# A change to a kernel

A Trainium2 kernel in raw Bass. Each change is traced through the code before it is run; then its result is given, and at the end why.

## The inputs

The reference program's inputs, by name, type and shape:

~~~text
x: float32 [3125, 256]
src: int32 [100000]
dst: int32 [100000]
edge_attr_128: float32 [100000, 128]
edge_weight: float32 [100000]
edge_weight_n2: float32 [100000]
L0_gnn_W1: float32 [256, 256]
L0_gnn_W2: float32 [256, 256]
L1_gnn_Wn: float32 [256, 256]
L1_gnn_bn: float32 [256]
L1_gnn_We: float32 [256, 128]
L1_gnn_be: float32 [256]
L1_gnn_attn: float32 [1, 1, 256]
L2_gnn_gamma: float32 [256]
L2_gnn_beta: float32 [256]
L2_gnn_W_in: float32 [256, 256]
L2_gnn_b_in: float32 [256]
L2_gnn_W_out: float32 [256, 256]
L2_gnn_b_out: float32 [256]
L2_gnn_W_x2i: float32 [512, 512]
L2_gnn_b_x2i: float32 [512]
L2_gnn_W_h2h: float32 [256, 512]
L3_gnn_W_conv: float32 [256, 128]
L3_gnn_b_conv: float32 [128]
L3_gnn_W_lin: float32 [128, 64]
L3_gnn_b_lin: float32 [64]
L3_gnn_W_dec1: float32 [64, 128]
L3_gnn_b_dec1: float32 [128]
L3_gnn_W_dec2: float32 [128, 256]
L3_gnn_b_dec2: float32 [256]
~~~

## The kernel

This version passes the check below. Parts that the changes do not touch are left out, as marked.

~~~python
import concourse.bass as bass
from concourse import mybir
from contextlib import ExitStack
fp32 = mybir.dt.float32
bf16 = mybir.dt.bfloat16
i32 = mybir.dt.int32
ALU = mybir.AluOpType
ACT = mybir.ActivationFunctionType
AX = mybir.AxisListType
ds = bass.ds
N = 3125
E = 100000
D = 256
DE = 128
P = 125
NB = N // P
EC = E // P
L = 128
BUCKETS = NB * NB
G = 8
RING = 4
NC = (E + BUCKETS * (L - 1)) // L + (G - 1) * NB
NC = -(-NC // G) * G
NG = NC // G
NT = -(-NG // RING)
NGA = (NT + 1) * RING
NCA = NGA * G
F = 8
SRC, DST, WIN, WOUT, EDGE = range(5)
TS = 128
BIG = 1.0e30
MAGIC = 12582912.0
EPS = 1e-5
class Steps:
# ... lines 35 to 38 left out
    def sem(self, j):
        return self.sems[j % len(self.sems)]
# ... lines 41 to 43 left out
    def after(self, eng, i, j):
        eng.wait_ge(self.sem(j), (self._count(i, j) + 1) * self.amount)
    def freed(self, eng, i, j):
        eng.wait_ge(self.sem(j), self._count(i, j) * self.amount)
class Chain:
    def __init__(self, eng, sem, start=0):
        self.eng, self.sem, self.start, self.n = eng, sem, start, 0
    def __call__(self, ins):
        self.n += 1
        ins.then_inc(self.sem, 1)
        self.eng.wait_ge(self.sem, self.start + self.n)
class Scope:
# ... lines 56 to 59 left out
    def sb(self, name, shape, dt=fp32):
        return self.ctx.enter_context(self.nc.sbuf_tensor(f"{self.tag}_{name}", shape, dt))
    def ps(self, name, shape, dt=fp32):
        return self.ctx.enter_context(self.nc.psum_tensor(f"{self.tag}_{name}", shape, dt))
    def sem(self, name):
        self.sems.append(self.ctx.enter_context(self.nc.semaphore(f"{self.tag}_{name}")))
        return self.sems[-1]
    def registers(self, eng, name):
        if (eng, name) not in self.regs:
            self.regs[eng, name] = [self.ctx.enter_context(eng.register(f"{self.tag}_{name}{n}")) for n in range(G)]
        return self.regs[eng, name]
    def steps(self, name, slots=2, unroll=5, amount=1):
        return Steps([self.sem(f"{name}{s}") for s in range(slots)], unroll, amount)
# ... lines 73 to 78 left out
def phase_order(nc, k, src, dst, w_in, w_out, edge_attr, we, be, attn):
    ctx = ExitStack()
    with ctx:
# ... lines 82 to 96 left out
        with ExitStack() as inner:
# ... lines 98 to 110 left out
            grp = a.sb("grp", [NB, 1])
            g0 = a.sb("g0", [NB, 1])
# ... lines 113 to 122 left out
            loaded, consts, filled = a.sem("loaded"), a.sem("consts"), a.sem("filled")
            dve_chain, keyed, hot, turned = a.sem("dve_chain"), a.sem("keyed"), a.sem("hot"), a.sem("turned")
            copied, stored, counted, summed, m4ed = (a.sem(n) for n in ("copied", "stored", "counted", "summed", "m4ed"))
            grouped, prefixed, listed, rowed, packed = (a.sem(n) for n in ("grouped", "prefixed", "listed", "rowed", "packed"))
            spread, vdone = a.sem("spread"), a.sem("vdone")
            pool_chain = a.sem("pool_chain")
            with nc.Block() as block:
                @block.sync
                def _(sp):
# ... lines 132 to 144 left out
                    sp.wait_ge(copied, 2)
# ... lines 146 to 174 left out
                def _(dve):
# ... lines 176 to 179 left out
                    for t in range(2):
                        ins = v.tensor_scalar(attnb[:, t, :], k["ones"][:, :], attnc[:, t:t + 1], None, ALU.mult)
                    ins.then_inc(spread, 1)
                    for raw, blk, f in ((raws, sblk, SRC), (rawd, dblk, DST)):
                        chain(v.tensor_copy(node[:, :], raw[:, :]))
                        chain(v.tensor_scalar(tmp[:, :], node[:, :], -float(P // 2), 1.0 / P, ALU.add, ALU.mult))
                        chain(v.tensor_scalar(tmp[:, :], tmp[:, :], MAGIC, None, ALU.add))
                        chain(v.tensor_scalar(blk[:, :], tmp[:, :], -MAGIC, None, ALU.add))
                        chain(v.scalar_tensor_tensor(pay[:, :, f], blk[:, :], -float(P), node[:, :], ALU.mult, ALU.add))
                    v.scalar_tensor_tensor(key[:, :], dblk[:, :], float(NB), sblk[:, :], ALU.mult, ALU.add).then_inc(keyed, 1)
                    for blk, oh in ((sblk, ohs), (dblk, ohd)):
                        v.tensor_tensor(oh[:, :, :], blk[:, :].unsqueeze(2).to_broadcast([P, EC, NB]),
                                        io25[:, :].unsqueeze(1).to_broadcast([P, EC, NB]), ALU.is_equal).then_inc(hot, 1)
                    dve.wait_ge(counted, 1)
                    v.tensor_copy(m4[:, :], pM[0:4 * NB, 0:4 * NB]).then_inc(m4ed, 1)
                    dve.wait_ge(summed, 1)
                    chain(v.tensor_copy(tot[:, :], pK[0:NB, 0:NB]))
                    chain(v.tensor_scalar(nch[:, :], tot[:, :], (L - 1) / 2.0, 1.0 / L, ALU.add, ALU.mult))
                    chain(v.tensor_scalar(nch[:, :], nch[:, :], MAGIC, None, ALU.add))
                    chain(v.tensor_scalar(nch[:, :], nch[:, :], -MAGIC, None, ALU.add))
                    chain(v.tensor_tensor_scan(inc[:, :], one25[:, :], nch[:, :], 0.0, ALU.mult, ALU.add))
# ... lines 201 to 207 stand in the diff
                    chain(v.tensor_scalar(turns[:, :], turns[:, :], MAGIC, None, ALU.add))
                    chain(v.tensor_scalar(k["group_start"][0:1, 30:31], turns[:, :], -MAGIC, None, ALU.add))
                    chain(v.tensor_copy(g0[:, :], pK[0:NB, 256:257]))
                    chain(v.tensor_tensor(first[:, :], inc[:, :], nch[:, :], ALU.subtract))
                    chain(v.scalar_tensor_tensor(first[:, :], g0[:, :].to_broadcast([NB, NB]), float(G), first[:, :], ALU.mult, ALU.add))
                    chain(v.tensor_scalar(base[:, :], first[:, :], float(L), None, ALU.mult))
                    for q in range(NB):
                        chain(v.scalar_tensor_tensor(acc[:, :], ioc[:, :], first[:, q:q + 1], acc[:, :], ALU.is_ge, ALU.add))
                    dve.sem_inc(listed, 1)
                    dve.wait_ge(vdone, 1)
                    chain(v.tensor_copy(vrow[:, :], pK[0:P, 384:512]))
                    chain(v.tensor_copy(becol[:, :], pM[0:P, 256:257]))
                    for h in range(4):
                        w = NCA // 4
                        dve.wait_ge(rowed, h + 1)
                        chain(v.tensor_copy(row[:, h * w:(h + 1) * w], pR[0:1, (h % 2) * 512:(h % 2) * 512 + w]))
                        dve.sem_inc(packed, 1)
                    chain(v.tensor_scalar(row[:, :], row[:, :], -1.0, None, ALU.add))
                    chain(v.tensor_scalar(rq[:, :], row[:, :], -float(NB // 2), 1.0 / NB, ALU.add, ALU.mult))
# ... lines 227 to 233 left out
                def _(act):
# ... lines 235 to 237 left out
                    for t in range(2):
                        act.wait_ge(turned, t + 1)
                        nc.scalar.copy(keyt[:, t, :, :], pT[0:100, 8 * t:8 * t + 8, 0:P]).then_inc(copied, 1)
                @block.tensor
                def _(pe):
                    t_ = nc.tensor
# ... lines 244 to 269 left out
                    ins.then_inc(summed, 1)
                    pe.wait_ge(grouped, 1)
                    t_.matmul(pK[0:1, 128:128 + NB + 1], grp[:, :], ptri[:, 0:NB + 1], start=True, stop=True)
                    t_.matmul(pK[0:NB, 256:257], ptri[:, 0:NB], grp[:, :], start=True, stop=True).then_inc(prefixed, 1)
# ... lines 274 to 281 left out
        with ExitStack() as inner:
            b = Scope(nc, inner, "put")
            C = k["columns"]
            rows = b.sb("rows", [P, 2, C * P])
# ... lines 286 to 301 left out
            loaded = b.steps("loaded", 2, 2, 16)
# ... lines 303 to 308 left out
            counted, copied, cleared = b.sem("counted"), b.sem("copied"), b.sem("cleared")
            dve_chain, passed = b.sem("dve_chain"), b.sem("passed")
            slots = k["slots"].rearrange("l c f -> (l c) f")
            PER = 13
            with nc.Block() as block:
# ... lines 314 to 327 left out
                def _(dve):
# ... lines 329 to 332 left out
                    with dve.Fori(0, EC // C // 2) as i:
                        for h in range(2):
# ... lines 335 to 350 left out
                            dve.sem_inc(ranked.sem(h), 1)
# ... lines 352 to 364 left out
                            dve.sem_inc(placed.sem(h), 1)
                @block.scalar
                def _(act):
                    act.wait_ge(cleared, 2)
                    with act.Fori(0, EC // C // 2) as i:
                        for h in range(2):
                            g = 2 * i + h
                            looked.freed(act, i, h)
                            for j in range(C):
                                act.wait_ge(counted, g * C + j + 1)
                                nc.scalar.copy(pre[:, h, j, :], pK[0:NB, 0:NB]).then_inc(copied, 1)
                            sent.freed(act, i, h)
                            nc.scalar.copy(stage[h][:, :, 0:4], pay[:, ds(g * C, C), :]).then_inc(staged.sem(h), 1)
                @block.tensor
                def _(pe):
                    t_ = nc.tensor
                    t_.matmul(pK[0:NB, 0:NB], k["ident"][0:NB, 0:NB], base[:, :], start=True, stop=False,
                              skip_group_check=True).then_inc(counted, 1)
                    with pe.Fori(0, EC // C // 2) as i:
                        for h in range(2):
# ... lines 385 to 387 left out
                            for j in range(C):
                                pe.wait_ge(copied, g * C + j + 1)
# ... lines 390 to 395 left out
                def _(pool):
                    with pool.Fori(0, EC // C // 2) as i:
                        for h in range(2):
                            placed.after(pool, i, h)
                            staged.after(pool, i, h)
                            pool.sem_inc(passed, 1)
# ... lines 402 to 408 left out
class Norm:
    CHAINED = 5
    def __init__(self, s):
        self.stats, self.mv = s.sb("stats", [P, 2, 6]), s.sb("mv", [P, 2, 2])
        self.ve, self.sd, self.rs = s.sb("ve", [P, 2]), s.sb("sd", [P, 2]), s.sb("rs", [P, 2])
        self.shifted = s.steps("shifted")
        self.rooted = s.steps("rooted")
        self.passed = s.sem("passed")
    def on_dve(self, nc, dve, chain, i, j, r, y):
        h, v = j % 2, nc.vector
        chain(v.bn_stats(self.stats[:, h, :], r))
        dve.sem_inc(self.passed, 1)
        chain(v.bn_aggr(self.mv[:, h, :], self.stats[:, h, :]))
        chain(v.tensor_scalar(self.ve[:, h:h + 1], self.mv[:, h, 1:2], EPS, None, ALU.add))
        dve.sem_inc(self.shifted.sem(j), 1)
        self.rooted.after(dve, i, j)
        chain(v.reciprocal(self.rs[:, h:h + 1], self.sd[:, h:h + 1]))
        chain(v.tensor_scalar(y, r, self.mv[:, h, 0:1], self.rs[:, h:h + 1], ALU.subtract, ALU.mult))
    def on_act(self, nc, act, i, j):
        h = j % 2
        self.shifted.after(act, i, j)
        nc.scalar.activation(self.sd[:, h:h + 1], self.ve[:, h:h + 1], ACT.Sqrt).then_inc(self.rooted.sem(j), 1)
def load_rows(sp, rows, sem):
    for tile, vector in rows:
        sp.dma_start(tile[:, :], vector.partition_broadcast(P)).then_inc(sem, 16)
def group_range(eng, k, d):
    g0 = eng.value_load(k["group_start"][0:1, ds(d, 1)], min_val=0, max_val=NG - 1)
    g1 = eng.value_load(k["group_start"][0:1, ds(d + 1, 1)], min_val=1, max_val=NG)
# ... lines 437 to 443 stand in the diff
    return eng.value_load(k["group_start"][0:1, 30:31], min_val=1, max_val=NT)
def load_offsets(eng, s, name, table, c, most):
    regs = s.registers(eng, name)
    for q in range(0, G, 4):
        eng.load(regs[q:q + 4], table[0:1, ds(c + q, 4)])
    return [eng.snap(r, min_val=0, max_val=most) for r in regs]
def zero_tiles(nc, k, ps):
    for q in range(7):
        nc.tensor.matmul(ps[:, 512 * q:512 * q + 512], k["zeros_bf"][:, 0:128], k["zeros_bf"][:, :], start=True, stop=False,
                         skip_group_check=True)
class Ring:
    def __init__(self, s, parts):
        self.parts = parts
        self.buf = s.sb("ring", [L, RING, len(parts), G * P], bf16)
        self.landed = [s.sem(f"landed{r}") for r in range(RING)]
        self.arrived, self.passed = s.sem("arrived"), s.sem("ring_passed")
    def on_sp(self, sp, k, read):
# ... lines 461 to 468 left out
        with sp.Fori(0, turns_of(sp, k)) as i:
            for j in range(RING):
                g = RING * i + j
                for sem in read:
# ... lines 473 to 475 left out
                sp.sem_inc(self.arrived, 1)
# ... lines 477 to 479 left out
        sp.sem_inc(self.passed, 1)
    def part(self, g, n, c0=0, c1=G):
        return self.buf[:, ds(g % RING, 1), n, c0 * P:c1 * P].rearrange("p a n -> p (a n)")
def phase_adjacency(nc, k):
    ctx = ExitStack()
    with ctx:
        s = Scope(nc, ctx, "adj")
        T = s.sb("T", [P, 2, NB, P])
        ring = s.sb("ring", [L, RING, 2, G * P], bf16)
        deg, root = s.sb("deg", [P, NB]), s.sb("root", [P, NB])
        ps = s.ps("ps", [128, 4096])
        loaded, hot, used, moved, summed, ended, rooted, shifted, passed = (
            s.sem(n) for n in ("loaded", "hot", "used", "moved", "summed", "ended", "rooted", "shifted", "passed"))
        saved = [s.sem(f"saved{r}") for r in range(RING)]
        stored = [s.sem(f"stored{r}") for r in range(2)]
        with nc.Block() as block:
            @block.sync
            def _(sp):
                sp.dma_start(k["edges"][:, :, :], k["slots"]).then_inc(loaded, 16)
                turns = turns_of(sp, k)
                with sp.Fori(0, turns + 1) as i:
                    for j in range(RING):
                        g = RING * i + j
                        sp.wait_ge(hot, g + 1)
                        sp.dma_start(k["hot"][ds(g, 1)].rearrange("o p t n -> (o p) (t n)"),
                                     ring[:, j, :, :].rearrange("p t n -> p (t n)")).then_inc(saved[j], 16)
# ... lines 506 to 508 left out
                sp.sem_inc(passed, 1)
            @block.vector
            def _(dve):
                dve.wait_ge(loaded, 16)
                with dve.Fori(0, turns_of(dve, k) + 1) as i:
                    for j in range(RING):
                        g = RING * i + j
                        dve.wait_ge(used, g + 1)
# ... lines 517 to 522 left out
                dve.wait_ge(summed, NB)
                nc.vector.tensor_scalar(deg[:, :], ps[0:P, 3584:3584 + NB], 1.0, None, ALU.add).then_inc(shifted, 1)
                dve.wait_ge(rooted, 1)
                nc.vector.reciprocal(k["dinv"][:, :], root[:, :]).then_inc(ended, 1)
                dve.wait_ge(ended, 1)
            @block.scalar
            def _(act):
                with act.Fori(0, NB // 5) as i:
                    for j in range(5):
                        d = 5 * i + j
                        act.wait_ge(summed, d)
                        g1 = act.value_load(k["group_start"][0:1, ds(d + 1, 1)], min_val=1, max_val=NG)
# ... lines 535 to 545 left out
            def _(pe):
                t_ = nc.tensor
                pe.sem_inc(used, RING)
                with pe.Fori(0, NB // 5) as i:
                    for j in range(5):
                        d = 5 * i + j
                        g0, g1 = group_range(pe, k, d)
                        zero_tiles(nc, k, ps)
                        with pe.Fori(g0, g1) as g:
                            at = load_offsets(pe, s, "at", k["tile_at"], G * g, (NB - 1) * TS)
                            pe.wait_ge(hot, g + 1)
                            for c in range(G):
                                left, right = (ring[:, ds(g % RING, 1), f, c * P:(c + 1) * P].rearrange("p a n -> p (a n)")
# ... lines 559 to 569 left out
def phase_lookup(nc, k, tag, part, values, per_turn, finish, prepare=None):
    ctx = ExitStack()
    with ctx:
        s = Scope(nc, ctx, tag)
        ring = Ring(s, (part,))
# ... lines 575 to 581 left out
        split, chain_sem = s.sem("split"), s.sem("chain")
        flipped, copied = s.sem("flipped"), s.sem("copied")
        looked = s.steps("looked", 2, 2)
        finished = s.steps("finished", 2, 2)
        ended = s.sem("ended")
        with nc.Block() as block:
# ... lines 588 to 591 left out
            def _(pe):
                t_ = nc.tensor
# ... lines 594 to 600 left out
                def look(i, g, j):
                    at = load_offsets(pe, s, "at", k["parts_at"][part], G * g, (NB - 1) * 3)
# ... lines 603 to 613 left out
                pe.sem_inc(copied, 2)
# ... lines 615 to 621 left out
            def _(act):
                with act.Fori(0, turns_of(act, k)) as i:
                    for j in range(RING):
# ... lines 625 to 630 left out
                        nc.scalar.copy(turned[:, j % 2, :], pt[0:P, j % 2, :]).then_inc(copied, 1)
            @block.vector
            def _(dve):
                v = nc.vector
                chain = Chain(dve, chain_sem)
# ... lines 636 to 643 left out
                dve.sem_inc(split, 1)
                n = chain.n
                with dve.Fori(0, turns_of(dve, k)) as i:
                    for h in range(2):
                        g = RING * i + 2 * h
                        chain = Chain(dve, chain_sem, n + (2 * i + h) * per_turn)
                        looked.after(dve, i, h)
                        chain(v.tensor_reduce(z[:, h, :], pz[0:L, h, 0:6 * G].rearrange("p (c t) -> p c t", t=3), AX.X, ALU.add))
                        dve.sem_inc(finished.sem(h), 1)
# ... lines 653 to 655 left out
def phase_greatest(nc, k, logit, greatest):
    ctx = ExitStack()
    with ctx:
        s = Scope(nc, ctx, "max")
        ring = Ring(s, (DST,))
# ... lines 661 to 663 left out
        ps = s.ps("ps", [128, 4096])
        read, chain_a, chain_d, topped, turned, passed = (
            s.sem(n) for n in ("read", "chain_a", "chain_d", "topped", "turned", "passed"))
        with nc.Block() as block:
# ... lines 668 to 671 left out
            def _(dve):
                v = nc.vector
                with dve.Fori(0, NB) as d:
                    g0, g1 = group_range(dve, k, d)
                    chain = Chain(dve, chain_d, 2 * d)
                    chain(v.memset(top8[:, :, :], -BIG))
                    dve.sem_inc(passed, 1)
                    with dve.Fori(g0, g1) as g:
                        c1 = Chain(dve, chain_a, g * 3)
                        dve.wait_ge(ring.arrived, g + 1)
                        for h in range(2):
                            ins = v.tensor_scalar(far[:, h, :], ring.part(g, 0, 4 * h, 4 * h + 4), -1.0, BIG, ALU.add, ALU.mult)
                            c1(ins) if h == 1 else None
                        dve.sem_inc(read, 1)
                        for c in range(G):
                            ins = v.scalar_tensor_tensor(top8[:, c, :], far[:, c // 4, (c % 4) * P:(c % 4 + 1) * P],
                                                         logit[:, ds(G * g + c, 1)], top8[:, c, :], ALU.add, ALU.max)
                        c1(ins)
                        c1(v.tensor_copy(far[0:1, 0, 0:1], far[0:1, 0, 0:1]))
                    chain(v.tensor_reduce(tops[:, ds(d, 1), :].rearrange("p a n -> p (a n)"),
                                          top8[:, :, :].rearrange("p j q -> p q j"), AX.X, ALU.max))
                dve.sem_inc(topped, 1)
                dve.sem_inc(read, RING)
                dve.wait_ge(turned, 1)
                v.tensor_reduce(greatest, ps[0:P, 0:NB * L].rearrange("p (b l) -> p b l", l=L), AX.X, ALU.max).then_inc(topped, 1)
                dve.wait_ge(topped, 2)
            @block.tensor
            def _(pe):
                pe.wait_ge(topped, 1)
                for b in range(NB):
# ... lines 702 to 708 stand in the diff
        ring = Ring(s, (SRC, DST))
# ... lines 710 to 731 stand in the diff
                sp.dma_start(H[:, :, :], table.rearrange("b p n -> p b n")).then_inc(loaded, 16)
                ring.on_sp(sp, k, [left_ready.sem(1), right_ready.sem(1)])
# ... lines 734 to 809 stand in the diff
                hooks["pool"](pool)
        clear_semaphores(nc, s)
def phase_attended(nc, k, x1, x2):
    PER = 9
# ... lines 814 to 869 stand in the diff
        cleared, done, stored = s.sem("cleared"), s.sem("done"), s.sem("stored")
        def start(dve):
            nc.vector.memset(out[:, :, :], 0.0).then_inc(cleared, 1)
            dve.wait_ge(cleared, 1)
        def pool(pool):
# ... lines 875 to 883 stand in the diff
    k["gemm_turn"] += 1
    st = k["gemm_steps"]
    with ctx:
        s = Scope(nc, ctx, tag)
        x = s.sb("x", [P, 2, kc * 128])
        xt = s.sb("xt", [128, 2, kc, P])
        w = s.sb("w", [128, kc, width])
        y = s.sb("y", [P, 2, out_width])
        tiles = {name: s.sb(name, [P, vec.shape[-1]]) for name, vec in rows.items()}
        pt = s.ps("pt", [128, 2, 512])
        po = s.ps("po", [128, 2, 512])
        ready, chain_sem, prepared = s.sem("ready"), s.sem("chain"), s.sem("prepared")
        n_ready = 16 * (len(weights) + len(rows))
        with nc.Block() as block:
            @block.sync
            def _(sp):
                for wd, c0, n in weights:
                    sp.dma_start(w[:, :, c0:c0 + n], wd.rearrange("(t c) n -> c t n", c=128)).then_inc(ready, 16)
                load_rows(sp, [(tiles[name], vec) for name, vec in rows.items()], ready)
# ... lines 903 to 905 left out
                        sp.dma_start(x[:, j % 2, :], src[ds(5 * i + j, 1)].rearrange("o p n -> (o p) n")).then_inc(st["loaded"].sem(j), 16)
# ... lines 907 to 911 left out
                        pool.dma_start(out[ds(5 * i + j, 1)].rearrange("o p n -> (o p) n"), y[:, j % 2, :]).then_inc(st["stored"].sem(j), 16)
# ... lines 913 to 915 left out
            def _(act):
                with act.Fori(0, 5) as i:
                    for j in range(5):
                        st["turned"].after(act, i + i0, j)
                        st["multiplied"].freed(act, i + i0, j)
                        nc.scalar.copy(xt[:, j % 2, :, :], pt[:, j % 2, 0:kc * 128].rearrange("p (t q) -> p t q", q=128)[:, :, 0:P]
                                       ).then_inc(st["copied"].sem(j), 1)
            @block.tensor
            def _(pe):
                t_ = nc.tensor
# ... lines 926 to 931 left out
                def multiply(i, j):
                    st["copied"].after(pe, i + i0, j)
                    st["finished"].freed(pe, i + i0, j)
                    for t in range(kc):
                        ins = t_.matmul(po[0:P, j % 2, 0:width], xt[:, j % 2, t, :], w[:, t, :], start=(t == 0), stop=(t == kc - 1))
                    ins.then_inc(st["multiplied"].sem(j), 1)
# ... lines 938 to 945 left out
            def _(dve):
# ... lines 947 to 949 left out
                with dve.Fori(0, 5) as i:
                    for j in range(5):
                        b = 5 * i + j
                        chain = Chain(dve, chain_sem, b * chained)
# ... lines 954 to 957 left out
                        dve.sem_inc(st["finished"].sem(j), 1)
        clear_semaphores(nc, s)
def phase_apply(nc, k, tag, table, width, out, rows, chained, epilogue, resid=None, norm=False):
# ... lines 961 to 964 left out
    with ctx:
        s = Scope(nc, ctx, tag)
        H = s.sb("H", [P, NB, width])
        T = [s.sb(f"T{h}", [P, NB, P]) for h in range(2)]
        X = s.sb("X", [P, NB, D]) if resid is not None else None
# ... lines 970 to 972 left out
        po = s.ps("po", [128, 2, 512])
        nm = Norm(s) if norm else None
        ready, chain_sem = s.sem("ready"), s.sem("chain")
        n_ready = 16 * (1 + len(rows) + (resid is not None))
        with nc.Block() as block:
# ... lines 978 to 993 left out
                        pool.dma_start(out[ds(5 * i + j, 1)].rearrange("o p n -> (o p) n"), y[:, j % 2, :]).then_inc(st["stored"].sem(j), 16)
# ... lines 995 to 1006 left out
                        ins.then_inc(st["summed"].sem(j), 1)
# ... lines 1008 to 1014 left out
            def _(dve):
                dve.wait_ge(ready, n_ready)
                with dve.Fori(0, 5) as i:
                    for j in range(5):
# ... lines 1019 to 1022 left out
                        at = (lambda A: A[:, ds(b, 1), :].rearrange("p a n -> p (a n)"))
# ... lines 1024 to 1027 left out
                        dve.sem_inc(st["finished"].sem(j), 1)
        clear_semaphores(nc, s)
def phase_attention(nc, k, x1, x2):
    with ExitStack() as ctx:
        s = Scope(nc, ctx, "soft")
        k["prob"] = logit = s.sb("prob", [L, NCA])
# ... lines 1034 to 1038 left out
            chain(v.tensor_tensor(z, z, k["edges"][:, ds(c, 2 * G), EDGE], ALU.add))
# ... lines 1040 to 1045 left out
        done = s.sem("done")
# ... lines 1047 to 1054 left out
def phase_batch_norm(nc, k, x2, gamma, beta):
    ctx = ExitStack()
    with ctx:
        s = Scope(nc, ctx, "bn")
        X, Q = s.sb("X", [P, NB, D]), s.sb("Q", [P, NB, D])
# ... lines 1060 to 1062 left out
        loaded, meaned, centred, squared, varied, shifted, rooted, chain_sem, done, stored = (
            s.sem(n) for n in ("loaded", "meaned", "centred", "squared", "varied", "shifted", "rooted", "chain", "done", "stored"))
# ... lines 1065 to 1105 left out
def phase_gates(nc, k, x2, w_x2i, b_x2i, w_h2h, x3):
    ctx = ExitStack()
    KC = 3 * D // 128
    with ctx:
# ... lines 1110 to 1113 left out
        X, Hn = s.sb("X", [P, NB, D]), s.sb("Hn", [P, NB, D])
# ... lines 1115 to 1117 left out
        pt, po = s.ps("pt", [128, 2, 1024]), s.ps("po", [128, 2, 512])
        nm = Norm(s)
        ready, chain_sem = s.sem("ready"), s.sem("chain")
        i0 = 5 * k["gemm_turn"]
        k["gemm_turn"] += 1
        loaded, turned, copied, multiplied, finished, stored = (
            k["gemm_steps"][n].from_turn(i0) for n in ("loaded", "turned", "copied", "multiplied", "finished", "stored"))
        biased, gated = s.steps("biased"), s.steps("gated")
        PER = 5 + Norm.CHAINED
        with nc.Block() as block:
# ... lines 1128 to 1137 left out
                        sp.dma_start(x[:, j % 2, :], k["cat"][ds(5 * i + j, 1)].rearrange("o p n -> (o p) n")).then_inc(loaded.sem(j), 16)
# ... lines 1139 to 1147 left out
            def _(pe):
                t_ = nc.tensor
# ... lines 1150 to 1167 left out
            def _(act):
                def copy(i, j):
                    turned.after(act, i, j)
                    multiplied.freed(act, i, j)
                    nc.scalar.copy(xt[:, j % 2, :, :], pt[:, j % 2, 0:KC * 128].rearrange("p (t q) -> p t q", q=128)[:, :, 0:P]
                                   ).then_inc(copied.sem(j), 1)
# ... lines 1174 to 1184 left out
            def _(dve):
                v = nc.vector
                dve.wait_ge(ready, 80)
                with dve.Fori(0, 5) as i:
                    for j in range(5):
                        b, h = 5 * i + j, j % 2
                        chain = Chain(dve, chain_sem, b * PER)
                        at = (lambda A: A[:, ds(b, 1), :].rearrange("p a n -> p (a n)"))
# ... lines 1193 to 1207 left out
def phase_decoder(nc, k, h3, w_lin, b_lin, w_dec1, b_dec1, w_dec2, b_dec2, x3, out):
    ctx = ExitStack()
    HID0, HID1 = w_lin.shape
    with ctx:
# ... lines 1212 to 1216 left out
        X = s.sb("X", [P, NB, D])
        r, y = s.sb("r", [P, 2, D]), s.sb("y", [P, 2, D])
        pt, pz, pd, po = (s.ps(n, [128, 2, 512]) for n in ("pt", "pz", "pd", "po"))
        nm = Norm(s)
        ready, chain_sem = s.sem("ready"), s.sem("chain")
        i0 = 5 * k["gemm_turn"]
        k["gemm_turn"] += 1
        loaded, turned, copied, multiplied, finished, stored = (
            k["gemm_steps"][n].from_turn(i0) for n in ("loaded", "turned", "copied", "multiplied", "finished", "stored"))
        lined, z_ready, decoded, d_ready = (s.steps(n) for n in ("lined", "z_ready", "decoded", "d_ready"))
        PER = 2 + Norm.CHAINED
        with nc.Block() as block:
# ... lines 1229 to 1250 left out
            def _(pe):
                t_ = nc.tensor
# ... lines 1253 to 1304 left out
def build_program(nc, a, out):
    ctx = ExitStack()
    with ctx:
# ... lines 1308 to 1310 left out
        k = {
# ... lines 1312 to 1317 left out
            "hot": nc.dram_tensor("hot", [NGA, L, 2, G * P], bf16).ap(), "slots": dram("slots", [L, NCA, F]), "key_rows": dram("key_rows", [EC, P]), "dblk_rows": dram("dblk_rows", [EC, P]),
# ... lines 1319 to 1327 left out
        t1, t2, t3 = dram("t1", [NB, P, D]), dram("t2", [NB, P, D]), dram("t3", [NB, P, D + 1])
        h1, x1, x2, x3 = (dram(n, [NB, P, D]) for n in ("h1", "x1", "x2", "x3"))
# ... lines 1330 to 1334 left out
        with ExitStack() as inner:
            k["edges"] = inner.enter_context(nc.sbuf_tensor("edges", [L, NCA, F], fp32))
            phase_adjacency(nc, k)
            def scaled(width):
                def epilogue(dve, chain, b, po, y, tiles):
                    chain(v.tensor_scalar(y, po[:, 0:width], k["dinv"][:, ds(b, 1)], None, ALU.mult))
# ... lines 1341 to 1400 left out
~~~

## The check

Each version is built for the chip and then run in the instruction-level simulator with its race detector on. The run must end, and the outputs must be finite and agree with the reference within bounds. A version can fail by a data race, a semaphore race, a deadlock, NaN or inf, wrong values, a read of memory that it has not written, or a refusal by the build. The simulator fills memory that was never written with NaN and refuses most reads of bytes that still belong to an earlier tile.

## Change 1, to the kernel above

~~~diff
--- before.py
+++ after.py
@@ -201,7 +201,7 @@
                     chain(v.tensor_scalar(grp[:, :], inc[:, NB - 1:NB], (G - 1) / 2.0, 1.0 / G, ALU.add, ALU.mult))
                     chain(v.tensor_scalar(grp[:, :], grp[:, :], MAGIC, None, ALU.add))
                     chain(v.tensor_scalar(grp[:, :], grp[:, :], -MAGIC, None, ALU.add))
-                    v.tensor_scalar(grp[:, :], grp[:, :], 1.0, None, ALU.max).then_inc(grouped, 1)
+                    v.tensor_scalar(grp[:, :], grp[:, :], 2.0, None, ALU.max).then_inc(grouped, 1)
                     dve.wait_ge(prefixed, 1)
                     chain(v.tensor_copy(k["group_start"][0:1, 0:NB + 1], pK[0:1, 128:128 + NB + 1]))
                     chain(v.tensor_scalar(turns[:, :], pK[0:1, 128 + NB:129 + NB], (RING - 1) / 2.0, 1.0 / RING, ALU.add, ALU.mult))
@@ -437,7 +437,6 @@
     return g0, g1
 def tiles_of(ps):
     return ps[0:P, 0:NB * TS].rearrange("p (s q) -> p s q", q=TS)
-HALF = 12
 def word(k, c, f):
     return k["edges"][:, ds(c, 1), f:f + 1].rearrange("p a b -> p (a b)")
 def turns_of(eng, k):
@@ -702,7 +701,7 @@
                     ins = nc.tensor.transpose(ps[0:P, L * b:L * b + L], tops[:, b, :], k["ident"][:, :])
                 ins.then_inc(turned, 1)
         clear_semaphores(nc, s)
-def phase_weighted(nc, k, tag, by_dst, table, width, weight, dve_per_d, epilogue, make):
+def phase_weighted(nc, k, tag, by_dst, table, width, weight, make):
     ctx = ExitStack()
     with ctx:
         s = Scope(nc, ctx, tag)
@@ -710,22 +709,31 @@
         lf, rf = (SRC, DST) if by_dst else (DST, SRC)
         left, right = s.sb("left", [L, 2, 4, P]), s.sb("right", [L, 2, 4, P])
         H = s.sb("H", [P, NB, width])
-        T = s.sb("T", [P, NB, P])
+        T = [s.sb(f"T{h}", [P, NB, P]) for h in range(2)]
         ps = s.ps("ps", [128, 4096])
-        loaded, moved, summed = s.sem("loaded"), s.sem("moved"), s.sem("summed")
+        loaded, moved, last_moved = s.sem("loaded"), s.sem("moved"), s.sem("last_moved")
         left_ready, right_ready, used = s.steps("left", 2, 2), s.steps("right", 2, 2), s.steps("used", 2, 2)
-        multiplied, added = (s.steps("multiplied", 2, NB), s.steps("added", 2, NB)) if not by_dst else (None, None)
-        slot = (lambda h: ps[0:P, 3584 - 512 * (h % 2):3584 - 512 * (h % 2) + width])
+        half = 12 if by_dst else 16
+        summed, read = (s.sem("summed"), s.sem("read")) if by_dst else (None, None)
+        multiplied, added = (None, None) if by_dst else (s.steps("multiplied", 2, NB), s.steps("added", 2, NB))
+        product = (lambda h: ps[0:P, 3584 - 512 * (h % 2):3584 - 512 * (h % 2) + width])
+        s.read = read
         hooks = make(s)
-        def complete(eng, g1):
+        def blocks(eng, step):
+            for d in range(3):
+                step(d, d % 2, min(d, 2))
+            with eng.Fori(0, (NB - 3) // 2) as i:
+                for j in range(2):
+                    step(2 * i + 3 + j, (j + 1) % 2, 2)
+        def tiles_full(eng, g1):
             for h in range(2):
                 used.freed(eng, g1, h)
-        def tiles_free(eng, d):
-            if by_dst:
-                eng.wait_ge(summed, d)
-            else:
+        def tiles_free(eng, d, n):
+            if n == 2 and by_dst:
+                eng.wait_ge(summed, d - 1)
+            elif n == 2:
                 for h in range(2):
-                    multiplied.freed(eng, d, h)
+                    multiplied.freed(eng, d - 1, h)
         with nc.Block() as block:
             @block.sync
             def _(sp):
@@ -734,76 +742,114 @@
             @block.tensor
             def _(pe):
                 t_ = nc.tensor
-                pe.wait_ge(loaded, 16)
-                with pe.Fori(0, NB) as d:
+                def multiply(d, h, after_last):
+                    if by_dst:
+                        pe.wait_ge(moved, 2 * d + 2)
+                        if not isinstance(d, int) or d > 0:
+                            pe.wait_ge(read, d)
+                        for q in range(NB):
+                            ins = t_.matmul(product(0), T[h][:, q, :], H[:, q, :], start=(q == 0), stop=(q == NB - 1))
+                        ins.then_inc(summed, 1)
+                        return
+                    pe.wait_ge(moved, 2 * d + 2)
+                    for q in range(NB):
+                        if q == 1:
+                            pe.wait_ge(last_moved, after_last)
+                        if not isinstance(d, int) or d + q // 2 > 0:
+                            added.freed(pe, d, q)
+                        t_.matmul(product(q), T[h][:, q, :], H[:, ds(d, 1), :].rearrange("p a n -> p (a n)"),
+                                  start=True, stop=True).then_inc(multiplied.sem(q), 1)
+                def step(d, h, n):
                     g0, g1 = group_range(pe, k, d)
-                    if not by_dst:
-                        for h in range(2):
-                            added.freed(pe, d, h)
+                    if n > 0:
+                        pe.wait_ge(moved, 2 * d)
+                    if n == 2 and not by_dst:
+                        added.freed(pe, d - 1, 1)
                     zero_tiles(nc, k, ps)
                     with pe.Fori(g0, g1) as g:
                         at = load_offsets(pe, s, "at", k["tile_at"], G * g, (NB - 1) * TS)
-                        for h in range(2):
-                            left_ready.after(pe, g, h)
-                            right_ready.after(pe, g, h)
+                        for f in range(2):
+                            left_ready.after(pe, g, f)
+                            right_ready.after(pe, g, f)
                             for c in range(4):
-                                ins = t_.matmul(ps[0:P, ds(at[4 * h + c], P)], left[:, h, c, :], right[:, h, c, :],
+                                ins = t_.matmul(ps[0:P, ds(at[4 * f + c], P)], left[:, f, c, :], right[:, f, c, :],
                                                 start=False, stop=False, skip_group_check=True)
-                            ins.then_inc(used.sem(h), 1)
-                    pe.wait_ge(moved, 2 * d + 2)
-                    if by_dst:
-                        hooks["pe"](pe, d)
-                        for q in range(NB):
-                            ins = t_.matmul(slot(0), T[:, q, :], H[:, q, :], start=(q == 0), stop=(q == NB - 1))
-                        ins.then_inc(summed, 1)
-                    else:
-                        for q in range(NB):
-                            added.freed(pe, d, q)
-                            t_.matmul(slot(q), T[:, q, :], H[:, ds(d, 1), :].rearrange("p a n -> p (a n)"),
-                                      start=True, stop=True).then_inc(multiplied.sem(q), 1)
+                            ins.then_inc(used.sem(f), 1)
+                    if n > 0:
+                        multiply(d - 1, 1 - h, d + 1)
+                pe.wait_ge(loaded, 16)
+                blocks(pe, step)
+                multiply(NB - 1, (NB - 1) % 2, NB)
             @block.scalar
             def _(act):
-                with act.Fori(0, NB) as d:
+                def widen(g):
+                    act.wait_ge(ring.arrived, g + 1)
+                    for f in range(2):
+                        used.freed(act, g, f)
+                        nc.scalar.copy(left[:, f, :, :].rearrange("p c n -> p (c n)"), ring.part(g, lf, 4 * f, 4 * f + 4)
+                                       ).then_inc(left_ready.sem(f), 1)
+                def take(d):
+                    act.wait_ge(summed, d + 1)
+                    nc.scalar.copy(hooks["rows"](act, d), product(0)).then_inc(read, 1)
+                def step(d, h, n):
                     g0, g1 = group_range(act, k, d)
-                    with act.Fori(g0, g1) as g:
-                        act.wait_ge(ring.arrived, g + 1)
-                        for h in range(2):
-                            used.freed(act, g, h)
-                            nc.scalar.copy(left[:, h, :, :].rearrange("p c n -> p (c n)"), ring.part(g, lf, 4 * h, 4 * h + 4)
-                                           ).then_inc(left_ready.sem(h), 1)
-                    complete(act, g1)
-                    tiles_free(act, d)
-                    nc.scalar.copy(T[:, 0:HALF, :], tiles_of(ps)[:, 0:HALF, 0:P]).then_inc(moved, 1)
-                    hooks["act"](act, d)
+                    widen(g0)
+                    if n == 2 and by_dst:
+                        take(d - 2)
+                    with act.Fori(g0 + 1, g1) as g:
+                        widen(g)
+                    tiles_full(act, g1)
+                    tiles_free(act, d, n)
+                    nc.scalar.copy(T[h][:, 0:half, :], tiles_of(ps)[:, 0:half, 0:P]).then_inc(moved, 1)
+                    if n == 2 and by_dst:
+                        hooks["act"](act, d - 2)
+                blocks(act, step)
                 act.drain().then_inc(left_ready.sem(1), RING)
+                if by_dst:
+                    for d in (NB - 2, NB - 1):
+                        take(d)
+                        hooks["act"](act, d)
             @block.vector
             def _(dve):
                 v = nc.vector
-                hooks["dve"](dve)
-                with dve.Fori(0, NB) as d:
+                def add(d):
+                    for q in range(NB):
+                        out = hooks["sum"][:, q, :]
+                        multiplied.after(dve, d, q)
+                        v.tensor_tensor(out, out, product(q), ALU.add).then_inc(added.sem(q), 1)
+                def step(d, h, n):
                     g0, g1 = group_range(dve, k, d)
                     with dve.Fori(g0, g1) as g:
                         dve.wait_ge(ring.arrived, g + 1)
-                        for h in range(2):
-                            used.freed(dve, g, h)
-                            v.tensor_tensor(right[:, h, :, :], ring.part(g, rf, 4 * h, 4 * h + 4).rearrange("p (c n) -> p c n", n=P),
-                                            weight(G * g + 4 * h).unsqueeze(2).to_broadcast([L, 4, P]), ALU.mult
-                                            ).then_inc(right_ready.sem(h), 1)
-                    complete(dve, g1)
-                    tiles_free(dve, d)
-                    v.tensor_copy(T[:, HALF:NB, :], tiles_of(ps)[:, HALF:NB, 0:P]).then_inc(moved, 1)
+                        for f in range(2):
+                            used.freed(dve, g, f)
+                            v.tensor_tensor(right[:, f, :, :], ring.part(g, rf, 4 * f, 4 * f + 4).rearrange("p (c n) -> p c n", n=P),
+                                            weight(G * g + 4 * f).unsqueeze(2).to_broadcast([L, 4, P]), ALU.mult
+                                            ).then_inc(right_ready.sem(f), 1)
+                    tiles_full(dve, g1)
+                    tiles_free(dve, d, n)
                     if by_dst:
-                        dve.wait_ge(summed, d + 1)
-                        epilogue(dve, d, slot(0), hooks)
-                    else:
-                        out = hooks["sum"]
-                        for h in range(2):
-                            added.freed(dve, d, h)
-                        for q in range(NB):
-                            multiplied.after(dve, d, q)
-                            v.tensor_tensor(out[:, q, :], out[:, q, :], slot(q), ALU.add).then_inc(added.sem(q), 1)
+                        v.tensor_copy(T[h][:, half:NB, :], tiles_of(ps)[:, half:NB, 0:P]).then_inc(moved, 1)
+                        if n == 2:
+                            hooks["dve"](dve, d - 2)
+                        return
+                    v.tensor_copy(T[h][:, NB - 1, :], tiles_of(ps)[:, NB - 1, 0:P]).then_inc(last_moved, 1)
+                    v.tensor_copy(T[h][:, half:NB - 1, :], tiles_of(ps)[:, half:NB - 1, 0:P]).then_inc(moved, 1)
+                    if n > 0:
+                        if n == 2:
+                            for f in range(2):
+                                added.freed(dve, d - 1, f)
+                        add(d - 1)
+                hooks["start"](dve)
+                blocks(dve, step)
                 dve.drain().then_inc(right_ready.sem(1), RING)
-                if not by_dst:
+                if by_dst:
+                    for d in (NB - 2, NB - 1):
+                        hooks["dve"](dve, d)
+                else:
+                    for f in range(2):
+                        added.freed(dve, NB - 1, f)
+                    add(NB - 1)
                     hooks["done"](dve)
             @block.gpsimd
             def _(pool):
@@ -814,56 +860,58 @@
     def make(s):
         b = {n: s.sb(n, [P, w]) for n, w in (("den", 1), ("stats", 6), ("mv", 2), ("ve", 1), ("sd", 1), ("rs", 1), ("r", D), ("y", D))}
         X = s.sb("X", [P, NB, D])
-        xin, varied, rooted, read, finished, stored, chain, passed = (
-            s.sem(n) for n in ("xin", "varied", "rooted", "read", "finished", "stored", "chain", "passed"))
+        sums = s.sb("sums", [P, D + 1])
+        xin, varied, rooted, finished, stored, chain_sem, passed = (
+            s.sem(n) for n in ("xin", "varied", "rooted", "finished", "stored", "chain", "passed"))
         def pool(pool):
             pool.dma_start(X[:, :, :], x1.rearrange("b p n -> p b n")).then_inc(xin, 16)
             with pool.Fori(0, NB) as d:
                 pool.wait_ge(finished, d + 1)
                 pool.dma_start(x2[ds(d, 1)].rearrange("o p n -> (o p) n"), b["y"][:, :]).then_inc(stored, 16)
             pool.wait_ge(stored, 16 * NB)
+        def rows(act, d):
+            return sums[:, :]
         def act(act, d):
             act.wait_ge(varied, d + 1)
             nc.scalar.activation(b["sd"][:, :], b["ve"][:, :], ACT.Sqrt).then_inc(rooted, 1)
-        return {"pool": pool, "act": act, "dve": lambda dve: dve.wait_ge(xin, 16), "pe": lambda pe, d: pe.wait_ge(read, d),
-                "b": b, "X": X, "varied": varied, "rooted": rooted, "read": read, "finished": finished, "stored": stored,
-                "chain": chain, "passed": passed}
-    def epilogue(dve, d, po, h):
-        v, b = nc.vector, h["b"]
-        den, stats, mv, ve, sd, rs, r, y = (b[n][:, :] for n in ("den", "stats", "mv", "ve", "sd", "rs", "r", "y"))
-        chain = Chain(dve, h["chain"], d * PER)
-        chain(v.tensor_scalar(den, po[:, D:D + 1], 1e-16, None, ALU.add))
-        chain(v.reciprocal(den, den))
-        chain(v.tensor_scalar(r, po[:, 0:D], den, 0.0, ALU.mult, ALU.max))
-        dve.sem_inc(h["read"], 1)
-        chain(v.tensor_tensor(r, r, h["X"][:, ds(d, 1), :].rearrange("p a n -> p (a n)"), ALU.add))
-        chain(v.bn_stats(stats, r))
-        dve.sem_inc(h["passed"], 1)
-        chain(v.bn_aggr(mv, stats))
-        chain(v.tensor_scalar(ve, mv[:, 1:2], EPS, None, ALU.add))
-        dve.sem_inc(h["varied"], 1)
-        dve.wait_ge(h["rooted"], d + 1)
-        chain(v.reciprocal(rs, sd))
-        dve.wait_ge(h["stored"], 16 * d)
-        chain(v.tensor_scalar(y, r, mv[:, 0:1], rs, ALU.subtract, ALU.mult))
-        assert chain.n == PER, chain.n
-        dve.sem_inc(h["finished"], 1)
-    phase_weighted(nc, k, "att", True, k["t3"], D + 1, lambda c: k["prob"][:, ds(c, 4)], PER, epilogue, make)
+        def dve(dve, d):
+            v = nc.vector
+            den, stats, mv, ve, sd, rs, r, y = (b[n][:, :] for n in ("den", "stats", "mv", "ve", "sd", "rs", "r", "y"))
+            chain = Chain(dve, chain_sem, d * PER)
+            dve.wait_ge(s.read, d + 1)
+            chain(v.tensor_scalar(den, sums[:, D:D + 1], 1e-16, None, ALU.add))
+            chain(v.reciprocal(den, den))
+            chain(v.tensor_scalar(r, sums[:, 0:D], den, 0.0, ALU.mult, ALU.max))
+            chain(v.tensor_tensor(r, r, X[:, ds(d, 1), :].rearrange("p a n -> p (a n)"), ALU.add))
+            chain(v.bn_stats(stats, r))
+            dve.sem_inc(passed, 1)
+            chain(v.bn_aggr(mv, stats))
+            chain(v.tensor_scalar(ve, mv[:, 1:2], EPS, None, ALU.add))
+            dve.sem_inc(varied, 1)
+            dve.wait_ge(rooted, d + 1)
+            chain(v.reciprocal(rs, sd))
+            if not isinstance(d, int) or d > 0:
+                dve.wait_ge(stored, 16 * d)
+            chain(v.tensor_scalar(y, r, mv[:, 0:1], rs, ALU.subtract, ALU.mult))
+            assert chain.n == PER, chain.n
+            dve.sem_inc(finished, 1)
+        return {"pool": pool, "rows": rows, "act": act, "dve": dve, "start": lambda dve: dve.wait_ge(xin, 16)}
+    phase_weighted(nc, k, "att", True, k["t3"], D + 1, lambda c: k["prob"][:, ds(c, 4)], make)
 def phase_gated_in(nc, k, table):
     def make(s):
         y = s.sb("y", [P, D])
-        read, stored = s.sem("read"), s.sem("stored")
+        stored = s.sem("stored")
         def pool(pool):
             with pool.Fori(0, NB) as d:
-                pool.wait_ge(read, d + 1)
+                pool.wait_ge(s.read, d + 1)
                 pool.dma_start(k["cat"][ds(d, 1), :, 0:D].rearrange("o p n -> (o p) n"), y[:, :]).then_inc(stored, 16)
             pool.wait_ge(stored, 16 * NB)
-        return {"pool": pool, "act": lambda act, d: None, "dve": lambda dve: None, "pe": lambda pe, d: pe.wait_ge(read, d),
-                "y": y, "read": read, "stored": stored}
-    def epilogue(dve, d, po, h):
-        dve.wait_ge(h["stored"], 16 * d)
-        nc.vector.tensor_copy(h["y"][:, :], po).then_inc(h["read"], 1)
-    phase_weighted(nc, k, "gin", True, table, D, lambda c: k["edges"][:, ds(c, 4), WIN], 0, epilogue, make)
+        def rows(act, d):
+            if not isinstance(d, int) or d > 0:
+                act.wait_ge(stored, 16 * d)
+            return y[:, :]
+        return {"pool": pool, "rows": rows, "act": lambda act, d: None, "dve": lambda dve, d: None, "start": lambda dve: None}
+    phase_weighted(nc, k, "gin", True, table, D, lambda c: k["edges"][:, ds(c, 4), WIN], make)
 def phase_gated_out(nc, k, table):
     def make(s):
         out = s.sb("out", [P, NB, D])
@@ -875,9 +923,8 @@
             pool.wait_ge(done, 1)
             pool.dma_start(k["cat"][:, :, D:2 * D].rearrange("b p n -> p b n"), out[:, :, :]).then_inc(stored, 16)
             pool.wait_ge(stored, 16)
-        return {"pool": pool, "act": lambda act, d: None, "dve": start, "pe": None, "sum": out,
-                "done": lambda dve: dve.drain().then_inc(done, 1)}
-    phase_weighted(nc, k, "gou", False, table, D, lambda c: k["edges"][:, ds(c, 4), WOUT], 0, None, make)
+        return {"pool": pool, "start": start, "sum": out, "done": lambda dve: dve.drain().then_inc(done, 1)}
+    phase_weighted(nc, k, "gou", False, table, D, lambda c: k["edges"][:, ds(c, 4), WOUT], make)
 def phase_gemm(nc, k, tag, src, kc, weights, width, out, out_width, rows, chained, epilogue, prepare=None):
     ctx = ExitStack()
     i0 = 5 * k["gemm_turn"]
~~~

### Trace

1. Hunks in order.
 - Order phase: `grp` floor goes from 1.0 to 2.0, touching `group_start`.
 - `HALF` is removed.
 - `phase_weighted`: `T` becomes two tiles; `last_moved`, `read`, `half`, `product` and `blocks` are new; `multiply(d-1)` runs at the end of step d.
 - PE, ACT and DVE bodies are rewritten as `step`, plus `widen`, `take`, `add`.
 - `phase_attended`: a `sums` buffer; the epilogue becomes `hooks["dve"]`; `read` moves to the scope.
 - `phase_gated_in`: ACT writes `y`. `phase_gated_out`: the hooks shrink.

2. Floor of 2. ACT now runs `widen(g0)` and then `act.Fori(g0 + 1, g1)`. A block of one group would make that loop's range empty; with the floor the range holds at least one group. NC = 179375//128 + 175 = 1576, so NG = 197. A block averages 4000 edges over 25 buckets, 160 each, which is about two chunks per bucket, so about 50 chunks and 7 groups. The floor then does not bind, and neither `max_val=NG` nor the buffers change.

3. Block walk. `blocks` calls d=0 (h 0, n 0), d=1 (h 1, n 1), d=2 (h 0, n 2). The loop has (25-3)//2 = 11 trips of two: d=3 with h=1, d=4 with h=0, up to d=24 with h=0. Parity matches d%2 throughout. `multiply(d - 1, 1 - h, ...)` therefore reads the tile written at step d-1, and the tail `multiply(24, 0, 25)` reads `T[0]`. All 25 blocks are multiplied once.

4. PSUM layout. Tiles lie at 128·s, so tile 24 is at 3072, bank 6. `product(0)` is at 3584, bank 7; `product(1)` is at 3072, on top of tile 24. Copies: by_dst has ACT on tiles 0-11 (banks 0-2) and DVE on 12-24 (banks 3-6). Otherwise ACT has 0-15 (banks 0-3) and DVE has 24, then 16-23 (banks 4-5). No bank is shared between the two copying engines. Bank 7 is outside `zero_tiles`' seven banks.

5. Can zeroing at step d destroy tiles not yet moved? `if n > 0: pe.wait_ge(moved, 2 * d)` asks for two increments from each of blocks 0..d-1. Could ACT supply d+1 and DVE d-1? ACT's copy of step d follows `tiles_full`, which needs `used` to reach g1, and PE raises that only after this wait. The count cannot be met by the wrong increments.

6. gated_out, bank 6. At step d, `multiply(d-1)` does q=0 into bank 7, then `pe.wait_ge(last_moved, d+1)` before q=1. DVE moves tile 24 of block d first and raises `last_moved`, without needing q=1. At d=1 the wait is 2: steps 0 and 1. The tail waits for 25: all steps. While PE then writes bank 6, DVE reads only banks 4-5. Afterwards, zeroing at d+1 needs the odd products of d-1 read: `added.freed(pe, d, 1)`. Assuming `_count` numbers 13 even and 12 odd entries per unroll of 25, as its uses imply, the wait is 12·d, all odd adds of blocks 0..d-1. At step 2 it is 12, block 0's odd adds; at step 1 no product has been written yet. Bank 6 is ordered.

7. gated_out products. q=2 of block 0 waits for even count 1 (the add of q=0); q=0 and q=1 of block 0 skip a wait of zero. For block 5, q=0 waits 65, all earlier even adds. DVE's `add` takes `multiplied.after` one by one, so PE and DVE alternate on banks 6 and 7. Before each `add(d-1)` with n=2, DVE waits for its own adds of blocks up to d-2, which covers the read-modify-write of `out`; for `add(0)`, `start` has waited on `cleared`. The tail waits `freed(24)` before `add(24)`.

8. Reuse of `T[h]`. gated_out waits `multiplied.freed(d-1)`: blocks 0..d-2 multiplied, and d-2 is the last user of `T[h]`. by_dst waits `summed >= d-1`, the same blocks. Steps 0 and 1 write fresh tiles. Both copiers carry this wait.

9. by_dst handoff. PE at step d waits `read >= d-1` before overwriting bank 7, which is `take(d-2)`. ACT runs `take(d-2)` in step d after `widen(g0)`, waiting `summed >= d-1`, raised by `multiply(d-2)` at the end of PE's step d-1. Trip d=2: `take(0)` waits 1 and `multiply(1)` waits read 1. Trip 24: `take(22)`, then `multiply(23)`. Tail: `take(23)` waits 24, `multiply(24)` waits read 24, `take(24)` waits 25. No cycle. `take` reads bank 7 while PE accumulates in banks 0-6.

10. Is `sums` overwritten while DVE reads it? `take(d-1)` comes after `hooks["act"](d-2)`, which waits `varied >= d-1`; DVE raises that only after the chained op that made `r`. The tail alternates take and act, keeping this. `sd` is rewritten only after the next `varied`, later on DVE than its reciprocal. First read: DVE waits `s.read >= d+1`, and `s.read` is set before `make(s)`.

11. Deadlock between ACT and DVE at step d: DVE's hook waits `rooted`, and ACT gives it after its copy, which needs `used`. PE's groups need `right_ready`, and DVE finished those before its hook. The order holds. The drains raise `left_ready` and `right_ready` by RING only after `tiles_full`, when PE has consumed every group.

12. gated_in. ACT waits `stored >= 16*d` before writing `y`, skipped for block 0; the pool issues each DMA only after `read`. One DMA is in flight per count, so 16·d means all landed, as the Trainium skill's DMA page requires of a full increment.

13. Legality and space. The ACT copy from PSUM into fp32 SBUF is allowed, and the 257-wide product fits a bank. Attended tiles: ring 16000, left and right 8000, H 25700, T 25000, X 25600, small ones about 3.2 KB, near 103.5 KB. With `edges` 52.2 KB and `prob` 6.5 KB this is about 162 KB of roughly 208; the offset rows printed by name add some 20 KB. Room remains. Whether an omitted line of another phase names `HALF` is not shown.

14. Weighing. No printed line leaves an access unordered. The riskiest new access is `product(1)` over tile 24 in bank 6, closed by `pe.wait_ge(last_moved, after_last)` and, for the next zeroing, `added.freed(pe, d - 1, 1)`. The forecast is a pass.

Verdict before the run: it passes the check (chance of passing: 84 in 100).

### Result

The version passed the check.

## Why change 1 passed

A near version was refused by the build:

~~~text
ValueError: I-8694 (InstTensorCopy): ins[0], tensor 'att_ps', is in PSUM, which the Pool engine (nc.gpsimd) cannot read or write, and the compiler refuses it. Issue this instruction on nc.vector or nc.scalar, or give it a tensor in SBUF
  line 855, in _: step(d, False)
  line 852, in step: hooks["pool"](pool, d, full, lambda out: nc.gpsimd.tensor_copy(out, product(0)).then_inc(read, 1))
  line 871, in pool: copy(sums[:, ds(d % 2, 1), :].rearrange("p a n -> p (a n)"))
  line 852, in <lambda>: hooks["pool"](pool, d, full, lambda out: nc.gpsimd.tensor_copy(out, product(0)).then_inc(read, 1))
~~~

From that version to this one (the hunks that bear on the fault; 4 others are left out):

~~~diff
--- before.py
+++ after.py
@@ -746,5 +746,6 @@
                     if by_dst:
                         pe.wait_ge(moved, 2 * d + 2)
-                        pe.wait_ge(read, d + 1)
+                        if not isinstance(d, int) or d > 0:
+                            pe.wait_ge(read, d)
                         for q in range(NB):
                             ins = t_.matmul(product(0), T[h][:, q, :], H[:, q, :], start=(q == 0), stop=(q == NB - 1))
@@ -778,27 +779,35 @@
                         multiply(d - 1, 1 - h, d + 1)
                 pe.wait_ge(loaded, 16)
-                if by_dst:
-                    pe.sem_inc(read, 1)
                 blocks(pe, step)
                 multiply(NB - 1, (NB - 1) % 2, NB)
             @block.scalar
             def _(act):
+                def widen(g):
+                    act.wait_ge(ring.arrived, g + 1)
+                    for f in range(2):
+                        used.freed(act, g, f)
+                        nc.scalar.copy(left[:, f, :, :].rearrange("p c n -> p (c n)"), ring.part(g, lf, 4 * f, 4 * f + 4)
+                                       ).then_inc(left_ready.sem(f), 1)
+                def take(d):
+                    act.wait_ge(summed, d + 1)
+                    nc.scalar.copy(hooks["rows"](act, d), product(0)).then_inc(read, 1)
                 def step(d, h, n):
                     g0, g1 = group_range(act, k, d)
-                    with act.Fori(g0, g1) as g:
-                        act.wait_ge(ring.arrived, g + 1)
-                        for f in range(2):
-                            used.freed(act, g, f)
-                            nc.scalar.copy(left[:, f, :, :].rearrange("p c n -> p (c n)"), ring.part(g, lf, 4 * f, 4 * f + 4)
-                                           ).then_inc(left_ready.sem(f), 1)
+                    widen(g0)
+                    if n == 2 and by_dst:
+                        take(d - 2)
+                    with act.Fori(g0 + 1, g1) as g:
+                        widen(g)
                     tiles_full(act, g1)
                     tiles_free(act, d, n)
                     nc.scalar.copy(T[h][:, 0:half, :], tiles_of(ps)[:, 0:half, 0:P]).then_inc(moved, 1)
-                    if n == 2:
-                        hooks["act"](act, d - 2, h)
+                    if n == 2 and by_dst:
+                        hooks["act"](act, d - 2)
                 blocks(act, step)
                 act.drain().then_inc(left_ready.sem(1), RING)
-                for d in (NB - 2, NB - 1):
-                    hooks["act"](act, d, d % 2)
+                if by_dst:
+                    for d in (NB - 2, NB - 1):
+                        take(d)
+                        hooks["act"](act, d)
             @block.vector
             def _(dve):
@@ -845,16 +854,5 @@
             @block.gpsimd
             def _(pool):
-                if not by_dst:
-                    hooks["pool"](pool)
-                    return
-                def step(d, full):
-                    pool.wait_ge(summed, d + 1)
-                    hooks["pool"](pool, d, full, lambda out: nc.gpsimd.tensor_copy(out, product(0)).then_inc(read, 1))
-                hooks["pool_start"](pool)
-                for d in range(2):
-                    step(d, False)
-                with pool.Fori(2, NB) as d:
-                    step(d, True)
-                hooks["pool_end"](pool)
+                hooks["pool"](pool)
         clear_semaphores(nc, s)
 def phase_attended(nc, k, x1, x2):
@@ -863,32 +861,26 @@
         b = {n: s.sb(n, [P, w]) for n, w in (("den", 1), ("stats", 6), ("mv", 2), ("ve", 1), ("sd", 1), ("rs", 1), ("r", D), ("y", D))}
         X = s.sb("X", [P, NB, D])
-        sums = s.sb("sums", [P, 2, D + 1])
-        xin, copied, taken, varied, rooted, finished, stored, chain_sem, passed = (
-            s.sem(n) for n in ("xin", "copied", "taken", "varied", "rooted", "finished", "stored", "chain", "passed"))
-        def pool(pool, d, full, copy):
-            if full:
-                pool.wait_ge(taken, d - 1)
-            copy(sums[:, ds(d % 2, 1), :].rearrange("p a n -> p (a n)"))
-            if full:
-                store(pool, d - 2)
-        def store(pool, d):
-            pool.wait_ge(finished, d + 1)
-            pool.dma_start(x2[ds(d, 1)].rearrange("o p n -> (o p) n"), b["y"][:, :]).then_inc(stored, 16)
-        def pool_end(pool):
-            for d in (NB - 2, NB - 1):
-                store(pool, d)
+        sums = s.sb("sums", [P, D + 1])
+        xin, varied, rooted, finished, stored, chain_sem, passed = (
+            s.sem(n) for n in ("xin", "varied", "rooted", "finished", "stored", "chain", "passed"))
+        def pool(pool):
+            pool.dma_start(X[:, :, :], x1.rearrange("b p n -> p b n")).then_inc(xin, 16)
+            with pool.Fori(0, NB) as d:
+                pool.wait_ge(finished, d + 1)
+                pool.dma_start(x2[ds(d, 1)].rearrange("o p n -> (o p) n"), b["y"][:, :]).then_inc(stored, 16)
             pool.wait_ge(stored, 16 * NB)
-        def act(act, d, h):
+        def rows(act, d):
+            return sums[:, :]
+        def act(act, d):
             act.wait_ge(varied, d + 1)
             nc.scalar.activation(b["sd"][:, :], b["ve"][:, :], ACT.Sqrt).then_inc(rooted, 1)
-        def dve(dve, d, h):
+        def dve(dve, d):
             v = nc.vector
             den, stats, mv, ve, sd, rs, r, y = (b[n][:, :] for n in ("den", "stats", "mv", "ve", "sd", "rs", "r", "y"))
             chain = Chain(dve, chain_sem, d * PER)
-            dve.wait_ge(s.read, d + 2)
-            chain(v.tensor_scalar(den, sums[:, h, D:D + 1], 1e-16, None, ALU.add))
+            dve.wait_ge(s.read, d + 1)
+            chain(v.tensor_scalar(den, sums[:, D:D + 1], 1e-16, None, ALU.add))
             chain(v.reciprocal(den, den))
-            chain(v.tensor_scalar(r, sums[:, h, 0:D], den, 0.0, ALU.mult, ALU.max))
-            dve.sem_inc(taken, 1)
+            chain(v.tensor_scalar(r, sums[:, 0:D], den, 0.0, ALU.mult, ALU.max))
             chain(v.tensor_tensor(r, r, X[:, ds(d, 1), :].rearrange("p a n -> p (a n)"), ALU.add))
             chain(v.bn_stats(stats, r))
@@ -899,24 +891,25 @@
             dve.wait_ge(rooted, d + 1)
             chain(v.reciprocal(rs, sd))
-            dve.wait_ge(stored, 16 * d)
+            if not isinstance(d, int) or d > 0:
+                dve.wait_ge(stored, 16 * d)
             chain(v.tensor_scalar(y, r, mv[:, 0:1], rs, ALU.subtract, ALU.mult))
             assert chain.n == PER, chain.n
             dve.sem_inc(finished, 1)
-        return {"pool": pool, "pool_end": pool_end, "act": act, "dve": dve, "start": lambda dve: dve.wait_ge(xin, 16),
-                "pool_start": lambda pool: pool.dma_start(X[:, :, :], x1.rearrange("b p n -> p b n")).then_inc(xin, 16)}
+        return {"pool": pool, "rows": rows, "act": act, "dve": dve, "start": lambda dve: dve.wait_ge(xin, 16)}
     phase_weighted(nc, k, "att", True, k["t3"], D + 1, lambda c: k["prob"][:, ds(c, 4)], make)
 def phase_gated_in(nc, k, table):
     def make(s):
-        y = s.sb("y", [P, 2, D])
+        y = s.sb("y", [P, D])
         stored = s.sem("stored")
-        def pool(pool, d, full, copy):
-            if full:
-                pool.wait_ge(stored, 16 * (d - 1))
-            copy(y[:, ds(d % 2, 1), :].rearrange("p a n -> p (a n)"))
-            pool.wait_ge(s.read, d + 2)
-            pool.dma_start(k["cat"][ds(d, 1), :, 0:D].rearrange("o p n -> (o p) n"),
-                           y[:, ds(d % 2, 1), :].rearrange("p a n -> p (a n)")).then_inc(stored, 16)
-        return {"pool": pool, "pool_start": lambda pool: None, "pool_end": lambda pool: pool.wait_ge(stored, 16 * NB),
-                "act": lambda act, d, h: None, "dve": lambda dve, d, h: None, "start": lambda dve: None}
+        def pool(pool):
+            with pool.Fori(0, NB) as d:
+                pool.wait_ge(s.read, d + 1)
+                pool.dma_start(k["cat"][ds(d, 1), :, 0:D].rearrange("o p n -> (o p) n"), y[:, :]).then_inc(stored, 16)
+            pool.wait_ge(stored, 16 * NB)
+        def rows(act, d):
+            if not isinstance(d, int) or d > 0:
+                act.wait_ge(stored, 16 * d)
+            return y[:, :]
+        return {"pool": pool, "rows": rows, "act": lambda act, d: None, "dve": lambda dve, d: None, "start": lambda dve: None}
     phase_weighted(nc, k, "gin", True, table, D, lambda c: k["edges"][:, ds(c, 4), WIN], make)
 def phase_gated_out(nc, k, table):
~~~

In this version the attended and gated-in sums leave PSUM through the Activation queue: `nc.scalar.copy(hooks["rows"](act, d), product(0)).then_inc(read, 1)`, fp32 into `sums` or `y` in SBUF. The near version gave that copy to Pool: `nc.gpsimd.tensor_copy(out, product(0)).then_inc(read, 1)`. The message names `ins[0], tensor 'att_ps'` and states the deciding rule, that the Pool engine cannot read or write PSUM. The Trainium skill's PSUM page says the same. The build stopped at the first call, `step(d, False)`. The gated-in phase used the same lambda and did not get that far. Here the Pool body is `hooks["pool"](pool)`, which only waits and issues DMAs on SBUF and DRAM.

Moving the copy makes ACT both feed `left` and empty bank 7, so order could break there. `take(d - 2)` waits `summed` to reach d-1, which PE raises in `multiply(d-2)` at the end of its step d-1, while the groups of step d touch only banks 0 to 6. PE overwrites bank 7 only after `pe.wait_ge(read, d)`. `sums` is now a single buffer, kept safe because `take(d-1)` follows ACT's wait on `varied` for block d-2, raised after DVE has made `r`.

On a chip. No chip run of this version is shown, and a pass in the simulator leaves that open.

The trace in hindsight. The forecast was right. Step 13 decided the point on which the near version fell: an ACT copy from PSUM into fp32 SBUF is legal. Steps 9 and 10 closed the handoff through `read`, `summed` and `varied`. One sentence of step 6 is too narrow: while PE writes the odd products into bank 6, DVE's `add` also reads the even products in bank 7, not only banks 4-5; the banks still differ, so the step's conclusion stands. Recounted: NG 197, NCA 1632, `edges` 52224 bytes, attended tiles about 103.4 KB, 12·d odd and 13·d even adds. Step 6 rests on the left-out `_count`, step 13 on an estimate of "some 20 KB" and on omitted lines that might name `HALF`; the pass settles these for the build and this input. Step 2's 7 groups per block assumes evenly spread edges, whose data is not printed.

To carry over. When the evacuation of a matmul result is moved to another engine, check first that the engine can reach PSUM (Pool cannot), then that its new place in that engine's queue does not wait on work it must itself feed.
